# A change to a kernel

A Trainium2 kernel in raw Bass. Each change is traced through the code before it is run; then its result is given, and at the end why.

## The inputs

From the reference program:

~~~python
kernel_name = 'mk_gnn_preln_d2_gnn_r64_59b6d0'
~~~

The reference program's inputs, by name, type and shape:

~~~text
x: float32 [100000, 64]
src: int32 [50000]
dst: int32 [50000]
edge_attr_32: float32 [50000, 32]
L0_gnn_u: float32 [16, 1]
L0_gnn_W1: float32 [97, 128]
L0_gnn_b1: float32 [128]
L0_gnn_W2: float32 [128, 64]
L0_gnn_b2: float32 [64]
L1_gnn_W: float32 [64, 64]
L1_gnn_b: float32 [64]
~~~

## The kernel

This version passes the check below. Parts that the changes do not touch are left out, as marked.

~~~python
from contextlib import ExitStack
import concourse.bass as bass
from concourse import mybir
F32 = mybir.dt.float32
I32 = mybir.dt.int32
U32 = mybir.dt.uint32
U8 = mybir.dt.uint8
BF16 = mybir.dt.bfloat16
F16 = mybir.dt.float16
ALU = mybir.AluOpType
ACT = mybir.ActivationFunctionType
AX = mybir.AxisListType
P = 128
N = 100000
E = 50000
FE = 32
D = 64
HID = 128
EPS = 1e-5
COLS = 512
POS = P * COLS
BT = 4
BLK = BT * P
BLOCKS = -(-E // BLK)
PAIRS = BLOCKS // 2
STEP = 1024
UNIT = 128
PER = 8
WP = 112
CONST = (126, 127)
AHEAD = 1
REC = 66
KEY = 64
ROW = 4 * REC
GROUPS = 800
SPAN = 12
LAST = BLOCKS * PER
PAD = GROUPS * UNIT
DUMMY = STEP
ROWS = BLOCKS * STEP + DUMMY
HALF_E = E // 2
LOW = 15
SPLIT = 507 * P
LOW_TOP = SPLIT + 255
HIGH_ADD = 2 ** 16 + 256 - SPLIT
BIG = 3.4028e38
XRING = 8
HRING = 2
LEAD = 4
SP_LOADS = (6, 4)
RRING = 4
WRING = 4
ORING = 3
TAIL = 12
SRC_REC, SRC_WIN, SRC_HOT, SRC_EXP, SRC_ADD, SRC_PUT = 1, 3, 5, 6, 7, 9
DST_TAKE, DST_CONV, DST_REC, DST_WIN, DST_HOT, DST_EXP, DST_ADD, DST_PUT = 1, 2, 3, 6, 8, 9, 10, 12
assert BLOCKS % 2 == 0 and N <= BLOCKS * STEP and PAD % STEP == 0
assert HALF_E < 2 ** LOW and LOW_TOP < 255 * 256 and PAD + HIGH_ADD < 2 ** 17
assert BT * REC <= DUMMY // P * D
assert HRING * STEP <= SPAN * GROUPS // 2
def valid(n):
    return 0 <= n < BLOCKS
def build(nc, x, src, dst, edge_attr, u, W1, b1, W2, b2, W, b, src_keys, dst_keys, src_cols, dst_cols, dst_lines, out):
    T = nc.dram_tensor("node_table", [ROWS, D], F32).ap()
    rows_src = nc.dram_tensor("rows_src", [3, POS], F32).ap()
    rows_dst = nc.dram_tensor("rows_dst", [1, POS], F32).ap()
    recs = [nc.dram_tensor(f"records{s}", [(BLOCKS + 1) * BLK, REC], F32).ap() for s in range(2)]
    with ExitStack() as ctx:
        def sb(name, shape, dt=F32):
            return ctx.enter_context(nc.sbuf_tensor(name, shape, dt))
        def ps(name, shape):
            return ctx.enter_context(nc.psum_tensor(name, shape, F32))
        def sem(name):
            return ctx.enter_context(nc.semaphore(name))
        def several(name, k):
            return [sem(f"{name}_{b_}") for b_ in range(k)]
        def two(name):
            return several(name, 2)
        ident = sb("ident", [P, P])
        one = sb("one", [P, P])
        pos_i = sb("pos_i", [P, COLS], I32)
        pos_f = sb("pos_f", [P, COLS])
# ... lines 83 to 159 left out
        wrong1 = sb("wrong1", [P, 1])
        fast = sb("fast", [1, 1], I32)
        xa = [sb(f"xa{b_}", [P, BT, D]) for b_ in range(XRING)]
# ... lines 163 to 172 left out
        win = [sb(f"win{b_}", [P, 8, REC]) for b_ in range(WRING)]
# ... lines 174 to 179 left out
        mv = [sb(f"mv{b_}", [P, BT, 2]) for b_ in range(2)]
        sd = [sb(f"sd{b_}", [P, BT]) for b_ in range(2)]
        rstd = [sb(f"rstd{b_}", [P, BT]) for b_ in range(2)]
        nmr = [sb(f"nmr{b_}", [P, BT]) for b_ in range(2)]
        hn = [sb(f"hn{b_}", [P, BT, D]) for b_ in range(2)]
# ... lines 185 to 189 left out
        p_m = [ps(f"p_m{b_}", [P, BLK]) for b_ in range(2)]
# ... lines 191 to 213 left out
        s_base = sem("starts_summed")
        s_wrong = sem("wrong_counted")
        s_wsum = sem("wrong_summed")
        s_fast = sem("choice_made")
        table_ok = sem("table_ok")
        s_tail = sem("tail_filled")
        s_tt = two("to_turn")
        s_pt = two("pe_turned")
        s_pw = sem("pe_weights")
        s_flip = sem("flips_counted")
        s_keys = sem("keys_made")
        s_gi = sem("gather_indices_ready")
        s_col = sem("sorted_columns_copied")
        s_row = sem("rows_ready")
        s_rw = sem("rows_written")
        s_wts = sem("weights_ready")
        pool_blocks = sem("pool_blocks")
        pe_blocks = sem("pe_blocks")
        sp_steps = sem("sp_steps")
        s_r0 = sem("r0_ready")
        s_preset = sem("windows_preset")
        s_preset1 = sem("dst_onehots_preset")
        s_start = sem("src_starts_ready")
        gathered = several("gathered", XRING)
        rows_in = two("rows_in")
        scaled, turned, scanned, feats_ok = sem("scaled"), sem("turned"), sem("scanned"), sem("feats_ok")
        z_ok, hid_ok, m_ok = sem("z_ok"), sem("hid_ok"), sem("m_ok")
        copied, keyed = sem("records_copied"), sem("keys_copied")
        rec_out = several("rec_out", RRING)
        win_in = several("win_in", WRING)
        hot_ok, expanded, added = sem("hot_ok"), sem("expanded"), sem("added")
        d_in = [two(f"dense_in{s}") for s in range(2)]
        d_out = [several(f"dense_out{s}", ORING) for s in range(2)]
        tail_in, tail_out = sem("tail_rows_in"), sem("tail_rows_out")
        stat_ok, var_ok, sd_ok, rstd_ok = sem("stat_ok"), sem("var_ok"), sem("sd_ok"), sem("rstd_ok")
        h_ok, ht_ok, hts_ok = sem("h_ok"), sem("ht_ok"), sem("hts_ok")
        g_dense_in, g_dense_ok, g_dense_out = two("g_dense_in"), two("g_dense_ok"), two("g_dense_out")
        g_row_in, g_row_ok, g_sent = two("g_row_in"), two("g_row_ok"), two("g_sent")
        g_pad, g_dst_in, g_rows_stored = sem("g_pad"), sem("g_dst_in"), sem("g_rows_stored")
        g_edge, g_source, g_x = sem("g_edge"), sem("g_source"), sem("g_x")
        g_bits, g_high, g_row = sem("g_bits"), sem("g_high"), sem("g_row")
        g_stat, g_var, g_sd, g_rstd = sem("g_stat"), sem("g_var"), sem("g_sd"), sem("g_rstd")
        g_norm, g_h, g_ht, g_c = sem("g_norm"), sem("g_h"), sem("g_ht"), sem("g_c")
        g_agg, g_carry, g_y, g_rec, g_stored = sem("g_agg"), sem("g_carry"), sem("g_y"), sem("g_rec"), sem("g_stored")
        turn_from, moves = [], 9 * 10 // 2
        for k in range(10, 17):
            turn_from.append(moves % 2)
            moves += 1 + (k - 9)
            turn_from.append(moves % 2)
            moves += 9
# ... lines 264 to 266 left out
        def as_row(c):
            return c.rearrange("(a n) -> a n", a=1)
        def as_rows(c):
            return c.rearrange("(p j) -> p j", j=COLS)
        def win_count(k):
            return sum(16 * PER for j in range(k % WRING, k + 1, WRING))
        def delta(k):
            side, n = divmod(k, BLOCKS)
            return p_d[side][n % len(p_d[side])][:, 0:BT * D].rearrange("p (t d) -> p t d", d=D)
        tail_rows = [ka, kb, ha, hb, tm, td, nodef, gidx_f, dn_f, ds_f, ends, sign_out]
        assert len(tail_rows) == TAIL and TAIL % 2 == 0
        ringed = (PAIRS, PAIRS - TAIL // 2)
        def tail_of(m):
            return tail_rows[m - (BLOCKS - TAIL)][:, :]
        def tail_block(table, m):
            return table[STEP * m:STEP * (m + 1), :].rearrange("(p s) d -> p (s d)", p=P)
        def rows_of(table, k):
            return table[STEP * 2 * k:STEP * (2 * k + 2), :].rearrange("(b p t) d -> p b (t d)", b=2, p=P)
        def looped_rows(table, m):
            return table[bass.ds(STEP * m, STEP), :].rearrange("(q p t) d -> p q (t d)", p=P, t=2)
        def buf_rows(tile, b_=0):
            return tile[:, b_, :].rearrange("p (q r) -> p q r", q=4)
        rec_bytes = [recs[s].rearrange("e r -> (e r)").bitcast(U8) for s in range(2)]
        def window_rows(side, at):
            return rec_bytes[side][bass.ds(at, WP * ROW)].rearrange("(p b) -> p b", b=ROW)
        def rec_rows(side, n):
            return recs[side][BLK * n:BLK * (n + 1), :].rearrange("(p t) r -> p (t r)", t=BT)
        @block.sync
        def _(sp):
# ... lines 296 to 316 left out
            for t in (T, out):
                sp.dma_start(t[BLOCKS * STEP:ROWS, :].rearrange("(p c) d -> p (c d)", p=P), pad_rec[:, :]).then_inc(s_tail, 16)
            def store_row(r, tile, nth):
                sp.wait_ge(s_row, nth)
                sp.dma_start(as_rows(rows_src[r]), tile[:, :]).then_inc(s_rw, 16)
# ... lines 322 to 325 left out
            def windows(side, m):
                g = BLOCKS * side + m
                starts = start_row[side][0:1, PER * m:PER * m + SP_LOADS[side]]
                _, at = nc.values_load_multi_w_load_instructions(starts, engines=[mybir.EngineType.SP], min_val=0, max_val=E * ROW,
                                                                 skip_runtime_bounds_check_because="each start is a count of rows, lowered to its limit on the chip")
                for n in range(AHEAD + 1) if m == 0 else [min(m + AHEAD, BLOCKS - 1)]:
                    stored = BLOCKS * side + n
                    sp.wait_ge(rec_out[stored % RRING], 16 * (stored // RRING + 1))
                if side == 1 or m == BLOCKS - 1:
                    sp.wait_ge(expanded, g - WRING + 1)
                for q in range(SP_LOADS[side]):
                    sp.dma_start(win[g % WRING][0:WP, q, :].bitcast(U8), window_rows(side, at[q])).then_inc(win_in[g % WRING], 16)
            def load_dense(side, k, table):
                if k >= 2 or side == 1:
                    sp.wait_ge(added, BLOCKS * side + max(2 * k - 2, 0))
                sp.dma_start(din[k % 2][:, :, :], rows_of(table, k)).then_inc(d_in[side][k % 2], 16)
            def store_dense(side, k, table):
                sp.wait_ge(added, BLOCKS * side + 2 * k + 2)
                sp.dma_start(rows_of(table, k), dout[k % ORING][:, :, :]).then_inc(d_out[side][k % ORING], 16)
# ... lines 345 to 347 left out
            for n in range(BLOCKS + SRC_PUT + 2):
                if n == SRC_WIN:
                    sp.wait_ge(s_preset, WRING)
                    sp.wait_ge(s_tail, 64)
                    sp.wait_ge(s_start, 1)
# ... lines 353 to 365 left out
                def store_tail(m):
                    sp.wait_ge(added, BLOCKS + m + 1)
                    sp.dma_start(tail_block(out, m), tail_of(m)).then_inc(tail_out, 16)
# ... lines 369 to 381 left out
                def dense(side, table, to):
                    def step(n):
                        sp.dma_start(buf_rows(din[0]), looped_rows(table, n)).then_inc(g_dense_in[side], 16)
                        sp.wait_ge(g_dense_ok[side], n + 1)
                        sp.dma_start(looped_rows(to, n), buf_rows(dout[0])).then_inc(g_dense_out[side], 16)
                        sp.wait_ge(g_dense_out[side], 16 * (n + 1))
                        sp.sem_inc(sp_steps, 1)
                    with nc.sync.Fori(0, BLOCKS - 1) as n:
                        step(n)
                    step(BLOCKS - 1)
                def load_records(side):
                    with nc.sync.Fori(0, BLOCKS) as n:
                        sp.dma_start(rec[0][:, :, 0:D], recs[side][bass.ds(BLK * n, BLK), 0:D].rearrange("(p t) d -> p t d", t=BT)).then_inc(g_row_in[side], 16)
                        sp.wait_ge(g_sent[side], 16 * BT * (n + 1))
                        sp.sem_inc(sp_steps, 1)
# ... lines 397 to 414 left out
        def _(pool):
            g = nc.gpsimd
            step = [0]
            def link(ins):
                step[0] += 1
                ins.then_inc(s_pool, 1)
                pool.wait_ge(s_pool, step[0])
# ... lines 422 to 428 left out
            pool.wait_ge(s_numbers, 1)
            g.iota(limit_i[:, :], [[BLK, GROUPS // PER], [0, PER]], base=(AHEAD + 1) * BLK - 2 * WP, channel_multiplier=0).then_inc(s_numbers, 1)
            pool.wait_ge(s_numbers, 2)
            g.iota(node_of_i[:, :], [[1, STEP]], base=0, channel_multiplier=0).then_inc(s_numbers, 1)
            pool.wait_ge(s_numbers, 3)
            pool.wait_ge(s_keys, 1)
# ... lines 435 to 457 left out
            def gather_attr(n):
                behind = n - LEAD
                for t in range(BT):
                    if t == 0 and n >= XRING:
                        pool.wait_ge(turned, n - XRING + 1)
                    if t == 1 and valid(behind):
                        pool.wait_ge(feats_ok, behind + 1)
                    elif t == 2 and valid(behind - SRC_ADD):
                        pool.wait_ge(added, behind - SRC_ADD + 1)
                    elif t == 3 and valid(behind - SRC_HOT):
                        pool.wait_ge(hot_ok, behind - SRC_HOT + 1)
                    g.indirect_dma_start(
                        out=xa[n % XRING][:, t, 0:FE], out_offset=None, in_=edge_attr,
                        in_offset=bass.IndirectOffsetOnAxis(ap=gi[0][:, BT * n + t:BT * n + t + 1], axis=0)).then_inc(gathered[n % XRING], 16)
            def gather_x(n):
                k = BLOCKS + n
                behind = n - LEAD
                if n < XRING:
                    pool.wait_ge(turned, k - XRING + 1)
                for t in range(BT):
                    if t == 0 and valid(behind):
                        pool.wait_ge(var_ok, behind + 1)
                    elif t == 1 and valid(behind - DST_HOT):
                        pool.wait_ge(hot_ok, BLOCKS + behind - DST_HOT + 1)
                    elif t == 2 and valid(behind):
                        pool.wait_ge(h_ok, behind + 1)
                    elif t == 3 and valid(behind - DST_ADD):
                        pool.wait_ge(added, BLOCKS + behind - DST_ADD + 1)
                    g.indirect_dma_start(
                        out=xa[k % XRING][:, t, :], out_offset=None, in_=T,
                        in_offset=bass.IndirectOffsetOnAxis(ap=gi[1][:, BT * n + t:BT * n + t + 1], axis=0)).then_inc(gathered[k % XRING], 16)
            pool.wait_ge(s_gi, 1)
            for n in range(BLOCKS):
                gather_attr(n)
            for b_ in range(XRING):
                pool.wait_ge(gathered[b_], 16 * BT * len(range(b_, BLOCKS, XRING)))
            pool.wait_ge(s_base, 2)
            for r, t in enumerate(hot1):
                g.tensor_copy(t[96:P, :, :], ident[96:P, CONST[1]:CONST[1] + 1].unsqueeze(2).to_broadcast([P - 96, PER, UNIT])).then_inc(s_preset1, 1)
                pool.wait_ge(s_preset1, r + 1)
            pool.wait_ge(s_fast, 1)
# ... lines 499 to 504 left out
                def scatter(side, table):
                    with g.Fori(0, BLOCKS) as n:
                        pool.wait_ge(g_row_ok[side], n + 1)
                        pool.sem_inc(pool_blocks, 1)
                        for t in range(BT):
                            g.indirect_dma_start(
                                out=table, out_offset=bass.IndirectOffsetOnAxis(ap=stage_i[:, t:t + 1], axis=0),
                                in_=whole[:, t, :], in_offset=None, compute_op=ALU.add).then_inc(g_sent[side], 16)
                    pool.wait_ge(g_sent[side], 16 * BT * BLOCKS)
# ... lines 514 to 529 left out
        def _(act):
            s = nc.scalar
            def count_below(plane):
                for k in range(SPAN):
                    last = s.activation(sign_out[:, :], plane[:, :], ACT.Sign, bias=bound[:, k:k + 1], scale=-1.0,
                                        accum_out=signs[:, k:k + 1])
                    last.then_inc(s_signs, 1)
                    signs_n[0] += 1
                    if k < SPAN - 1:
                        act.wait_ge(s_signs, signs_n[0])
# ... lines 540 to 566 left out
            for r, t in enumerate(win):
                s.copy(t[96:P, :, 0:D], added_rows[96:P, :].unsqueeze(1).to_broadcast([P - 96, PER, D])).then_inc(s_preset, 1)
                act.wait_ge(s_preset, r + 1)
            def upper_windows(side, m):
                g = BLOCKS * side + m
                starts = start_row[side][0:1, PER * m + SP_LOADS[side]:PER * (m + 1)]
                _, at = nc.values_load_multi_w_load_instructions(starts, engines=[mybir.EngineType.Activation], min_val=0, max_val=E * ROW,
                                                                 skip_runtime_bounds_check_because="each start is a count of rows, lowered to its limit on the chip")
                for n in range(AHEAD + 1) if m == 0 else [min(m + AHEAD, BLOCKS - 1)]:
                    stored = BLOCKS * side + n
                    act.wait_ge(rec_out[stored % RRING], 16 * (stored // RRING + 1))
                if side == 1 and m < WRING or m >= BLOCKS - DST_WIN:
                    act.wait_ge(expanded, g - WRING + 1)
                for q in range(PER - SP_LOADS[side]):
                    s.dma_start(win[g % WRING][0:WP, SP_LOADS[side] + q, :].bitcast(U8), window_rows(side, at[q])).then_inc(win_in[g % WRING], 16)
            def load_rows(k):
                act.wait_ge(feats_ok, 2 * k - 2)
                for r in range(3):
                    s.dma_start(c_rows[k % 2][FE * r:FE * (r + 1), :], rows_src[r, 2 * BLK * k:2 * BLK * (k + 1)].partition_broadcast(FE)).then_inc(rows_in[k % 2], 16)
            def hidden(n):
                act.wait_ge(z_ok, n + 1)
                s.activation(hid[n % 2][:, :].rearrange("p (t n) -> p n t", n=P), p_z[n % 2][:, :].rearrange("p (n t) -> p n t", t=BT),
                             ACT.Relu, bias=bias_z[:, :]).then_inc(hid_ok, 1)
            def record(side, n):
                k = BLOCKS * side + n
                act.wait_ge(m_ok, k + 1)
                keys = s.copy(rec[k % RRING][:, :, KEY], rn[side][:, BT * n:BT * (n + 1)])
                if side == 0:
                    keys.then_inc(keyed, 1)
                else:
                    s.copy(rec[k % RRING][:, :, 0:D], delta(k)).then_inc(copied, 1)
            def store_rec(side, n):
                k = BLOCKS * side + n
                if side == 0:
                    act.wait_ge(keyed, k + 1)
                act.wait_ge(copied, k + 1)
                s.dma_start(rec_rows(side, n), rec[k % RRING][:, :, :].rearrange("p t r -> p (t r)")).then_inc(rec_out[k % RRING], 16)
            def from_columns(to, of):
                return s.copy(to[:, :].rearrange("c (n t) -> c t n", t=BT), of[:, :].rearrange("c (t n) -> c t n", n=P))
# ... lines 606 to 633 left out
            def deviation(n):
                act.wait_ge(var_ok, n + 1)
                s.activation(sd[n % 2][:, :], mv[n % 2][:, :, 1], ACT.Sqrt, bias=eps_t[:, :]).then_inc(sd_ok, 1)
            def take_turned(n):
                act.wait_ge(ht_ok, n + 1)
                s.activation(agg[n % 2][:, :], p_g[n % 2][:, 0:2 * P], ACT.Relu).then_inc(hts_ok, 1)
# ... lines 640 to 651 left out
            with act.Else():
                with s.Fori(0, BLOCKS) as n:
                    act.wait_ge(g_var, n + 1)
                    s.activation(sd[0][:, :], mv[0][:, :, 1], ACT.Sqrt, bias=eps_t[:, :]).then_inc(g_sd, 1)
                    act.wait_ge(g_norm, n + 1)
                    for t in range(BT):
# ... lines 658 to 661 left out
        def _(dve):
            step = [0]
            v = nc.vector
            def link(ins):
                step[0] += 1
                ins.then_inc(s_v, 1)
                dve.wait_ge(s_v, step[0])
# ... lines 669 to 676 left out
            def halves_first():
                link(v.tensor_scalar(half_a[:, :].rearrange("p (q n) -> p q n", n=P), flip[:, 6:7, :].to_broadcast([P, BT, P]), -0.5, 0.5, ALU.mult, ALU.add))
            def row_of_empty():
                dve.wait_ge(s_w, 192)
                link(v.scalar_tensor_tensor(bias_z[:, :], w1u[:, :], u_s[:, 0:1], b1_s[:, :], ALU.mult, ALU.add))
                v.tensor_scalar(r0[:, :], bias_z[:, :].to_broadcast([P, P]), 0.0, None, ALU.max).then_inc(s_r0, 1)
                v.tensor_scalar(relub[:, :], b_bc[:, :], 0.0, None, ALU.max)
            def weights_turned():
                dve.wait_ge(s_pw, 1)
                v.tensor_scalar(c_neg[:, :], p_g[0][:, 0:D], -1.0, None, ALU.mult)
                v.tensor_copy(wb_s[0:D, :], p_g[1][0:D, 0:D])
                for h in range(2):
                    v.tensor_copy(wd[D * h:D * (h + 1), h, :], p_g[1][D * h:D * (h + 1), 0:D])
                link(v.tensor_tensor(c_bc[:, :], p_g[0][:, 0:D], b2_bc[:, :], ALU.add))
            def positions():
                v.tensor_copy(pos_f[:, :], pos_i[:, :])
                link(v.tensor_scalar(srcs_i[:, :], pos_i[:, :], DUMMY - 1, None, ALU.bitwise_and))
                link(v.tensor_scalar(dummy_f[:, :], srcs_i[:, :], float(BLOCKS * STEP), None, ALU.add))
                link(v.tensor_scalar(next_pos[:, :], pos_f[:, :], 1.0, None, ALU.add))
            def constant_rows():
                link(v.tensor_scalar(part_f[:, :], c_bc[:, :], ident[:, CONST[0]:CONST[0] + 1], None, ALU.mult))
                link(v.scalar_tensor_tensor(added_rows[:, :], b_bc[:, :], ident[:, CONST[1]:CONST[1] + 1], part_f[:, :], ALU.mult, ALU.add))
                v.tensor_copy(rowmax[:, :], eps_t[:, :]).then_inc(s_wts, 1)
            def bounds(first_node_i):
                link(v.tensor_scalar(low_node_i[:, 0:1], first_node_i, 7, None, ALU.logical_shift_right))
                link(v.tensor_copy(low_node[:, :], low_node_i[:, 0:1]))
                link(v.tensor_scalar(bound_u[:, :], span_f[:, :], low_node[:, 0:1], None, ALU.add))
                v.tensor_scalar(bound[:, :], bound_u[:, :], float(UNIT), UNIT / 2 - 0.5, ALU.mult, ALU.add).then_inc(s_bound, 1)
            def rows_above():
                for k in range(SPAN):
                    v.tensor_scalar(above[:, k, :], group_of[:, :], bound_u[:, k:k + 1], None, ALU.is_gt)
                dve.wait_ge(s_signs, SPAN * 2)
                link(v.tensor_scalar(less[:, 1:SPAN + 1], signs[:, :], 0.5, COLS / 2, ALU.mult, ALU.add))
                v.tensor_tensor(in_group[:, :], less[:, 1:SPAN + 1], less[:, 0:SPAN], ALU.subtract).then_inc(s_above, 1)
            def dst_group_starts():
                dve.wait_ge(s_near, 1)
                dve.wait_ge(s_cast, 2)
                v.scalar_tensor_tensor(start_row[1][:, :], near_f[:, :], float(ROW), limit[:, :], ALU.mult, ALU.min)
                v.scalar_tensor_tensor(over2[:, :], near_f[:, :], float(ROW), limit[:, :], ALU.mult, ALU.is_gt)
                link(v.tensor_tensor(over[:, 0:LAST], near_f[:, 1:LAST + 1], near_f[:, 0:LAST], ALU.subtract))
                link(v.scalar_tensor_tensor(over[:, 0:LAST], over[:, 0:LAST], float(WP), over2[:, 0:LAST], ALU.is_gt, ALU.add))
                link(v.reduce_sum(wrong[0:1, 1:2], over[:, 0:LAST], AX.X))
                link(v.tensor_scalar(wrong[0:1, 5:6], near_f[:, LAST:LAST + 1], float(E), None, ALU.not_equal))
            def group_starts():
                dve.wait_ge(s_near, 2)
                v.scalar_tensor_tensor(start_row[0][:, :], start_f[:, :], float(ROW), limit[:, :], ALU.mult, ALU.min).then_inc(s_start, 1)
            def group_checks():
                last = LAST
                link(v.scalar_tensor_tensor(over2[:, :], start_f[:, :], float(ROW), limit[:, :], ALU.mult, ALU.is_gt))
                link(v.tensor_tensor(over[:, 0:last], start_f[:, 1:last + 1], start_f[:, 0:last], ALU.subtract))
                link(v.scalar_tensor_tensor(over[:, 0:last], over[:, 0:last], float(WP), over2[:, 0:last], ALU.is_gt, ALU.add))
                v.reduce_sum(wrong[0:1, 0:1], over[:, 0:last], AX.X)
                link(v.tensor_scalar(wrong[0:1, 4:5], start_f[:, last:last + 1], float(E), None, ALU.not_equal))
            def beside_turn(t):
# ... lines 731 to 750 left out
                elif t == 11:
                    positions()
            def permute(tile, up, down):
                v.tensor_scalar(tm[:, :].bitcast(I32), tile[:, :], 2 ** down - 1, up, ALU.bitwise_and, ALU.logical_shift_left)
                link(v.tensor_scalar(td[:, :].bitcast(I32), tile[:, :], down, 2 ** up - 1, ALU.logical_shift_right, ALU.bitwise_and))
                link(v.scalar_tensor_tensor(tile[:, :], tile[:, :], -1024, tm[:, :].bitcast(I32), ALU.bitwise_and, ALU.bitwise_or))
                link(v.tensor_tensor(tile[:, :], tile[:, :], td[:, :].bitcast(I32), ALU.bitwise_or))
            def encode():
                v.tensor_scalar(td[:, :], node_i[:, :], 2.0, float(HIGH_ADD - LOW_TOP), ALU.mult, ALU.add)
                link(v.tensor_scalar(ka[:, :], node_i[:, :], -1.0, float(LOW_TOP), ALU.mult, ALU.add))
                link(v.scalar_tensor_tensor(tm[:, :], node_i[:, :], float(SPLIT), td[:, :], ALU.is_ge, ALU.mult))
                link(v.tensor_tensor(kb[:, :].bitcast(I32), ka[:, :], tm[:, :], ALU.add))
                link(v.scalar_tensor_tensor(ka[:, :].bitcast(I32), kb[:, :].bitcast(I32), LOW, low_i[:, :], ALU.logical_shift_left, ALU.bitwise_or))
                link(v.tensor_scalar(kb[:, :], ka[:, :], psign[:, :], None, ALU.mult))
            def pairs(tile, d):
                w = tile[:, :].rearrange("p (n t d) -> p n t d", t=2, d=d)
                return w[:, :, 0, :], w[:, :, 1, :]
            def mirror(tile, m):
                w = tile[:, :].rearrange("p (n m) -> p n m", m=m)
                return w[:, :, 0:m // 2], w[:, :, m // 2:m][:, :, ::-1]
            def sort(to_turn, turned_by, beside=lambda t: None):
# ... lines 772 to 775 left out
                def finish(ins, last):
                    if last:
                        ins.then_inc(to_turn, 1)
                    else:
                        link(ins)
                def exchange(view, arg, of=None, last=False):
                    lo, hi = view(keys[0] if of is None else of, arg)
                    to_lo, to_hi = view(keys[1], arg)
                    if of is not None:
                        link(v.tensor_copy(to_hi, hi))
                        hi = to_hi
                    v.tensor_tensor(to_lo, lo, hi, ALU.max)
                    finish(v.tensor_tensor(to_hi, lo, hi, ALU.min), last)
                    keys.reverse()
                def exchange_halves(d, of=None, half_of=None, last=False, turned_next=False):
# ... lines 791 to 801 left out
                    step[0] += 1
                    v.tensor_tensor(apart, hlo, hhi, ALU.subtract).then_inc(s_v, 1)
                    v.tensor_tensor(to_lo, lo, hi, ALU.max)
                    v.tensor_tensor(to_hi, lo, hi, ALU.min)
# ... lines 806 to 840 left out
            def to_columns(tile, turned_):
                return v.tensor_copy(tile[:, :].rearrange("c (n t) -> c t n", t=BT),
                                     turned_[:, :].rearrange("c (t n) -> c t n", n=P))
            def decode(side):
                link(v.tensor_scalar(srcs_i[:, :], sorted_in[:, :].bitcast(I32), 2 ** LOW - 1, None, ALU.bitwise_and))
                link(v.scalar_tensor_tensor(gidx_f[:, :], half_a[:, :], float(HALF_E), srcs_i[:, :], ALU.mult, ALU.add))
                v.tensor_scalar(gidx_f[:, :], gidx_f[:, :], float(E - 1), None, ALU.min).then_inc(s_tt[side], 1)
                link(v.tensor_scalar(node_i[:, :].bitcast(U32), sorted_in[:, :].bitcast(U32), LOW, None, ALU.logical_shift_right))
                v.tensor_scalar(nodef[:, :], node_i[:, :], -1.0, float(LOW_TOP), ALU.mult, ALU.add)
# ... lines 850 to 857 left out
            def prepare(side, ka, kb):
# ... lines 859 to 875 left out
                if side == 0:
# ... lines 877 to 879 left out
                    link(v.scalar_tensor_tensor(kb[:, :], ka[:, :], -1.0, next_pos[:, :], ALU.mult, ALU.add))
                    v.reciprocal(ha[:, :], kb[:, :]).then_inc(s_tt[side], 1)
                    dve.wait_ge(s_tt[side], 19)
                    v.tensor_scalar(hb[:, :], ha[:, :], -1.0, 1.0, ALU.mult, ALU.add).then_inc(s_row, 1)
                link(v.tensor_tensor(ka[:, :], nodef[:, :], dummy_f[:, :], ALU.subtract))
                v.tensor_tensor(ka[:, :], ka[:, :], ends[:, :], ALU.mult)
                link(v.scalar_tensor_tensor(kb[:, :], nodef[:, :], 1.0, ends[:, :], ALU.add, ALU.mult))
# ... lines 887 to 896 left out
            decode(0)
            link(v.tensor_copy(low_node_i[:, 1:2], nodef[:, 0:1]))
            bounds(low_node_i[:, 1:2])
            prepare(0, sorted_in, spare)
            link(v.memset(carry[:, :], 0.0))
            def scale_attr(n):
                dve.wait_ge(gathered[n % XRING], 16 * BT * (n // XRING + 1))
                v.tensor_tensor(xa[n % XRING][:, :, FE:2 * FE], xa[n % XRING][:, :, 0:FE],
                                share[:, BT * n:BT * (n + 1)].unsqueeze(2).to_broadcast([P, BT, FE]), ALU.mult).then_inc(scaled, 1)
            def scans(n):
                dve.wait_ge(turned, n + 1)
                if n % 2 == 0:
                    dve.wait_ge(rows_in[n // 2 % 2], 48 * (n // 4 + 1))
                if n >= 1:
                    dve.wait_ge(feats_ok, n)
                f, c, at = feats[n % 2], c_rows[n // 2 % 2], BLK * (n % 2)
                first = carry[:, 0:1] if n == 0 else feats[(n - 1) % 2][:, BLK - 1:BLK]
                v.tensor_tensor_scan(f[0:64, :], c[0:64, at:at + BLK], p_g[n % 2][0:64, :], first[0:64],
                                     ALU.mult, ALU.add)
                v.tensor_tensor_scan(f[64:96, :], c[64:96, at:at + BLK], p_g[n % 2][0:32, :], first[64:96],
                                     ALU.min, ALU.max).then_inc(feats_ok, 1)
            def onehots(side, m):
                k = BLOCKS * side + m
                if side == 1 and m < HRING:
                    dve.wait_ge(s_preset1, HRING)
                elif side == 1:
                    dve.wait_ge(expanded, k - HRING + 1)
                dve.wait_ge(win_in[k % WRING], win_count(k))
                v.scalar_tensor_tensor(hots[side][m % HRING][0:WP, :, :],
                                       win[k % WRING][0:WP, :, KEY:KEY + 1].to_broadcast([WP, PER, UNIT]), -float(STEP * m),
                                       node_of[0:WP, :].rearrange("p (s n) -> p s n", n=UNIT), ALU.add, ALU.is_equal).then_inc(hot_ok, 1)
            def add_dense(side, m):
                k, pair_, b_ = BLOCKS * side + m, m // 2, m % 2
                dve.wait_ge(expanded, k + 1)
                if pair_ >= ringed[side]:
                    if m == 2 * ringed[side]:
                        dve.wait_ge(tail_in, 16 * TAIL)
                    v.scalar_tensor_tensor(tail_of(m), p_e[side][m % len(p_e[side])][:, :], 0.0, tail_of(m),
                                           ALU.max, ALU.add).then_inc(added, 1)
                    return
                if b_ == 0:
                    dve.wait_ge(d_in[side][pair_ % 2], 16 * (pair_ // 2 + 1))
                    if pair_ >= ORING:
                        dve.wait_ge(d_out[side][pair_ % ORING], 16 * (pair_ // ORING))
                to = p_e[side][m % len(p_e[side])]
                if side == 0:
                    ins = v.tensor_tensor(dout[pair_ % ORING][:, b_, :], to[:, :], din[pair_ % 2][:, b_, :], ALU.add)
                else:
                    ins = v.scalar_tensor_tensor(dout[pair_ % ORING][:, b_, :], to[:, :], 0.0, din[pair_ % 2][:, b_, :], ALU.max, ALU.add)
                ins.then_inc(added, 1)
            def less_constant(n):
                dve.wait_ge(m_ok, n + 1)
                v.tensor_tensor(rec[n % RRING][:, :, 0:D], delta(n), c_neg[:, :].unsqueeze(1).to_broadcast([P, BT, D]), ALU.add).then_inc(copied, 1)
            dve.wait_ge(s_cast, 2)
            dve.wait_ge(s_near, 1)
            dve.wait_ge(s_col, 1)
            scale_attr(0)
            scale_attr(1)
            for n in range(BLOCKS + SRC_ADD):
                if valid(n):
                    scans(n)
                if valid(n - SRC_ADD):
                    add_dense(0, n - SRC_ADD)
                if valid(n + 2):
                    scale_attr(n + 2)
                if valid(n - SRC_HOT):
                    onehots(0, n - SRC_HOT)
                if valid(n - SRC_REC):
                    less_constant(n - SRC_REC)
                if n == 1:
                    rows_above()
                if n == 9:
                    dve.wait_ge(s_dcols, 16)
                    permute(gi[1], 3, 7)
                    v.tensor_copy(rowmax[:, :], eps_t[:, :]).then_inc(s_drows, 1)
                if n == 3:
                    group_starts()
                if n == 10:
                    dst_group_starts()
                if n == 13:
                    group_checks()
                if n == 15:
                    v.reduce_sum(wrong1[:, :], wrong[:, :], AX.X).then_inc(s_wrong, 1)
                if n == 17:
                    dve.wait_ge(s_wsum, 1)
                    v.tensor_scalar(fast[:, :], p_m[1][0:1, 0:1], 0.0, None, ALU.is_equal).then_inc(s_fast, 1)
            dve.wait_ge(table_ok, 1)
            dve.wait_ge(s_fast, 1)
            links = step[0]
            with dve.If(dve.value_load(fast[0:1, 0:1], min_val=0, max_val=1)):
                def moments(n):
                    k = BLOCKS + n
                    dve.wait_ge(gathered[k % XRING], 16 * BT * (k // XRING + 1))
                    for t in range(BT):
                        last = v.bn_stats(stat[n % 2][:, t, :], xa[k % XRING][:, t, :])
                    last.then_inc(stat_ok, 1)
                    dve.wait_ge(stat_ok, n + 1)
                    for t in range(BT):
                        last = v.bn_aggr(mv[n % 2][:, t, :], stat[n % 2][:, t, :])
                    last.then_inc(var_ok, 1)
                def normalize(n):
                    dve.wait_ge(sd_ok, n + 1)
                    v.reciprocal(rstd[n % 2][:, :], sd[n % 2][:, :]).then_inc(rstd_ok, 1)
                    dve.wait_ge(rstd_ok, n + 1)
                    for t in range(BT):
                        last = v.tensor_scalar(hn[n % 2][:, t, :], xa[(BLOCKS + n) % XRING][:, t, :], mv[n % 2][:, t, 0:1], rstd[n % 2][:, t:t + 1],
                                               ALU.subtract, ALU.mult)
                    last.then_inc(h_ok, 1)
                for n in range(BLOCKS + DST_ADD):
                    if valid(n):
                        moments(n)
                    if valid(n - DST_HOT):
                        onehots(1, n - DST_HOT)
                    if valid(n):
                        normalize(n)
                    if valid(n - DST_ADD):
                        add_dense(1, n - DST_ADD)
            with dve.Else():
                step[0] = links
                dve.wait_ge(s_col, 2)
                def dense(side, row):
                    def step(n):
                        dve.wait_ge(g_dense_in[side], 16 * (n + 1))
                        v.tensor_tensor(dout[0][:, 0, :].rearrange("p (q d) -> p q d", d=D),
                                        din[0][:, 0, :].rearrange("p (q d) -> p q d", d=D),
                                        row[:, :].unsqueeze(1).to_broadcast([P, 2 * BT, D]), ALU.add).then_inc(g_dense_ok[side], 1)
                        dve.wait_ge(g_dense_out[side], 16 * (n + 1))
                        v.tensor_copy(rowmax[:, :], eps_t[:, :])
                    with v.Fori(0, BLOCKS - 1) as n:
                        step(n)
                    step(BLOCKS - 1)
                def stage_rows(side):
                    with v.Fori(0, BLOCKS) as n:
                        dve.wait_ge(g_row_in[side], 16 * (n + 1))
                        v.tensor_copy(whole[:, :, :], rec[0][:, :, 0:D])
                        v.tensor_copy(stage_i[:, :], sx[:, bass.ds(BT * n, BT)]).then_inc(g_row_ok[side], 1)
                        dve.wait_ge(g_sent[side], 16 * BT * (n + 1))
                        v.tensor_copy(rowmax[:, :], eps_t[:, :])
# ... lines 1035 to 1048 left out
                with v.Fori(0, BLOCKS) as n:
# ... lines 1050 to 1053 left out
                    dve.wait_ge(g_bits, n + 1)
                    v.scalar_tensor_tensor(srow_a[:, :], source_i[:, :], -STEP, srow_a[:, :], ALU.bitwise_and, ALU.bitwise_or).then_inc(g_high, 1)
                    dve.wait_ge(g_high, n + 1)
                    v.tensor_tensor(source_i[:, :], srow_a[:, :], srow_b[:, :], ALU.bitwise_or).then_inc(g_row, 1)
# ... lines 1058 to 1066 left out
                    dve.wait_ge(g_sd, n + 1)
                    v.reciprocal(rstd[0][:, :], sd[0][:, :]).then_inc(g_rstd, 1)
                    dve.wait_ge(g_rstd, n + 1)
                    v.scalar_tensor_tensor(nmr[0][:, :], mv[0][:, :, 0], -1.0, rstd[0][:, :], ALU.mult, ALU.mult).then_inc(g_norm, 1)
                    dve.wait_ge(g_ht, n + 1)
                    v.tensor_copy(rowmax[:, :], eps_t[:, :])
# ... lines 1073 to 1078 left out
                    v.scalar_tensor_tensor(whole[:, :, :], p_m[0][:, 0:BT * D].rearrange("p (t d) -> p t d", d=D), 0.0,
                                           relub[:, :].unsqueeze(1).to_broadcast([P, BT, D]),
                                           ALU.max, ALU.subtract).then_inc(g_rec, 1)
                    dve.wait_ge(g_stored, 16 * (n + 1))
                    v.tensor_copy(rowmax[:, :], eps_t[:, :])
# ... lines 1084 to 1087 left out
        def _(pe):
# ... lines 1089 to 1091 left out
            def turn(to, of):
                for q in range(BT):
                    last = tr(to[:, q * P:(q + 1) * P], of[:, q * P:(q + 1) * P], ident[:, :])
                return last
            def turn_columns(to, of):
                for t in range(BT):
                    last = tr(to[:, t * P:(t + 1) * P], of[:, t::BT], ident[:, :])
                return last
            def sum_starts(side, nth):
                pe.wait_ge(s_above, nth)
                for h, row in enumerate(p_s[side]):
                    for k in range(SPAN):
                        last = mm(row[0:1, 0:400], in_group[:, k:k + 1], above[:, k, 400 * h:400 * (h + 1)],
                                  start=k == 0, stop=k == SPAN - 1)
                last.then_inc(s_base, 1)
            def sort_turns(to_turn, turned_by, between):
                for t, which in enumerate(turn_from):
                    pe.wait_ge(to_turn, t + 1)
                    last = turn(p_t, key_tiles[which])
                    if t == 13:
                        last = turn(p_u, hb)
                    last.then_inc(turned_by, 1)
                    between(t)
            def between_turns(t):
                if t == 7:
                    sum_starts(1, 1)
                elif t == 5:
                    pe.wait_ge(s_r0, 1)
                    mm(p_g[0][:, 0:D], r0[:, :], w2_s[:, :], start=True, stop=True)
                    tr(p_g[1][:, 0:D], w_s[:, :], ident[0:D, 0:D]).then_inc(s_pw, 1)
            def index_turns(side):
                pe.wait_ge(s_tt[side], 15)
                turn_columns(p_t, gidx_f).then_inc(s_pt[side], 1)
                pe.wait_ge(s_tt[side], 16)
                mm(p_u[:, 258:259], shifted[:, 0:P], side_out[:, 0:1], start=True, stop=True)
                mm(p_u[:, 259:260], shifted[:, 2:P + 2], side_out[:, 1:2], start=True, stop=True).then_inc(s_pt[side], 1)
            sort_turns(s_tt[0], s_pt[0], between_turns)
            index_turns(0)
            pe.wait_ge(s_tt[0], 17)
            tr(p_u[0:1, 0:P], rowmax[:, :], ident[:, :]).then_inc(s_pt[0], 1)
            pe.wait_ge(s_tt[0], 18)
            mm(p_u[:, 256:257], pmax[0:1, 0:P], one[0:1, 0:1], start=True, stop=True).then_inc(s_pt[0], 1)
            pe.wait_ge(s_tt[0], 19)
            turn_columns(p_u, ha).then_inc(s_pt[0], 1)
# ... lines 1136 to 1140 left out
            def turn_attr(n):
                if n == 1:
                    pe.wait_ge(s_col, 2)
                pe.wait_ge(scaled, n + 1)
                for t in range(BT):
                    last = tr(p_g[n % 2][0:2 * FE, t::BT], xa[n % XRING][:, t, :], ident[:, :])
                last.then_inc(turned, 1)
            def layer1(n):
                pe.wait_ge(feats_ok, n + 1)
                mm(p_z[n % 2][:, :], w1_s[:, :], feats[n % 2][:, :], start=True, stop=True).then_inc(z_ok, 1)
            def layer2(n):
                pe.wait_ge(hid_ok, n + 1)
                if n >= 1:
                    pe.wait_ge(copied, n)
                for t in range(BT):
                    last = mm(p_m[0][:, D * t:D * (t + 1)], hid[n % 2][:, P * t:P * (t + 1)], w2_s[:, :], start=True, stop=True)
                last.then_inc(m_ok, 1)
            def expand(side, m):
                k = BLOCKS * side + m
                ring = p_e[side]
                to = ring[m % len(ring)]
                if side == 1 or m >= 2:
                    pe.wait_ge(added, max(k - len(ring) + 1, BLOCKS * side))
                stream(to, BLK)
                pe.wait_ge(hot_ok, k + 1)
                for s in range(PER):
                    last = mm(to[:, D * s:D * (s + 1)], hots[side][m % HRING][:, s, :], win[k % WRING][:, s, 0:D], start=True, stop=True)
                last.then_inc(expanded, 1)
            def stream(bank, width):
                mm(bank[:, 0:width], one[:, :], one[:, :].unsqueeze(1).to_broadcast([P, width // P, P]), start=True, stop=True)
            turn_attr(0)
            for n in range(BLOCKS + SRC_EXP):
                if valid(n + 1):
                    turn_attr(n + 1)
                if n == 2:
                    sum_starts(0, 2)
                if n == 17:
                    pe.wait_ge(s_wrong, 1)
                    mm(p_m[1][0:1, 0:1], wrong1[:, 0:1], one[:, 0:1], start=True, stop=True).then_inc(s_wsum, 1)
                if valid(n - SRC_EXP):
                    expand(0, n - SRC_EXP)
                if valid(n - 1):
                    layer2(n - 1)
                if valid(n):
                    layer1(n)
            pe.wait_ge(s_fast, 1)
            with pe.If(pe.value_load(fast[0:1, 0:1], min_val=0, max_val=1)):
                def turn_h(n):
                    pe.wait_ge(h_ok, n + 1)
                    for h in range(2):
                        last = tr(p_g[n % 2][:, P * h:P * (h + 1)], hn[n % 2][:, 2 * h:2 * h + 2, :].rearrange("p t d -> p (t d)"), ident[:, :])
                    last.then_inc(ht_ok, 1)
                def conv(n):
                    k = BLOCKS + n
                    pe.wait_ge(hts_ok, n + 1)
                    pe.wait_ge(copied, max(k - 1, BLOCKS))
                    for h in range(2):
                        last = mm(p_d[1][n % 2][:, P * h:P * (h + 1)], agg[n % 2][:, P * h:P * (h + 1)], wd[:, :, :].rearrange("p t d -> p (t d)"),
                                  start=True, stop=True)
                    last.then_inc(m_ok, 1)
                for n in range(BLOCKS + DST_EXP):
                    if valid(n - DST_EXP):
                        expand(1, n - DST_EXP)
                    if valid(n - DST_EXP) and valid(n - DST_EXP + 1):
                        pe.wait_ge(added, max(BLOCKS + n - DST_EXP + 1 - len(p_e[1]) + 1, BLOCKS))
# ... lines 1206 to 1226 left out
_INS = ['x', 'src', 'dst', 'edge_attr_32', 'L0_gnn_u', 'L0_gnn_W1', 'L0_gnn_b1', 'L0_gnn_W2', 'L0_gnn_b2',
        'L1_gnn_W', 'L1_gnn_b']
def kernel(**inputs):
# ... lines 1230 to 1237 left out
    def halves(a):
        t = _np.full((2, POS // 2), PAD, _np.int32)
        t[:, :HALF_E] = a.reshape(2, HALF_E)
        return t.reshape(P, COLS)
    def lines(a, fill):
        t = _np.full(POS, fill, _np.int32)
        t[:E] = a
        return t.reshape(P, COLS)
    def columns(a, fill):
        return _np.ascontiguousarray(lines(a, fill).reshape(P, P, BT).transpose(1, 0, 2)).reshape(P, COLS)
# ... lines 1248 to 1252 left out
    for name, a in laid.items():
        arrays[f"in_{name}_dram"] = a
        args.append(nc.dram_tensor(f"in_{name}_dram", a.shape, _mybir.dt.from_np(a.dtype), kind="ExternalInput").ap())
    args.append(nc.dram_tensor("out_dram", (ROWS, D), _mybir.dt.float32, kind="ExternalOutput").ap())
# ... lines 1257 to 1261 left out
~~~

## The check

Each version is built for the chip and then run in the instruction-level simulator with its race detector on. The run must end, and the outputs must be finite and agree with the reference within bounds. A version can fail by a data race, a semaphore race, a deadlock, NaN or inf, wrong values, a read of memory that it has not written, or a refusal by the build. The simulator fills memory that was never written with NaN and refuses most reads of bytes that still belong to an earlier tile. The race detector takes semaphore waits and drains, with what follows from them, as order. Queue order serves between TensorE's matmuls and transposes, except in the row-tile case below; on another engine it does not order a compute instruction's write after an earlier compute instruction's read, whatever the distance. It also counts as data races, when nothing orders them, two engines on one PSUM bank and 32-partition quadrant, reads included; two matmuls from different row tiles of one tiling mode into one bank and quadrant; and two Pool instructions in which different Q7 cores both read or both write the same 16 partitions, the cores being counted from each operand's start partition. A wait on an engine's compute instruction covers its earlier compute instructions. Most reads of SBUF or PSUM bytes last written under another tensor's name are refused, padding included.

## Change 1, to the kernel above

~~~diff
--- before.py
+++ after.py
@@ -54,6 +54,7 @@
 TAIL = 12
 SRC_REC, SRC_WIN, SRC_HOT, SRC_EXP, SRC_ADD, SRC_PUT = 1, 3, 5, 6, 7, 9
 DST_TAKE, DST_CONV, DST_REC, DST_WIN, DST_HOT, DST_EXP, DST_ADD, DST_PUT = 1, 2, 3, 6, 8, 9, 10, 12
+KEY_AT, RSTD_AT = 416, 448
 assert BLOCKS % 2 == 0 and N <= BLOCKS * STEP and PAD % STEP == 0
 assert HALF_E < 2 ** LOW and LOW_TOP < 255 * 256 and PAD + HIGH_ADD < 2 ** 17
 assert BT * REC <= DUMMY // P * D
@@ -239,6 +240,7 @@
         scaled, turned, scanned, feats_ok = sem("scaled"), sem("turned"), sem("scanned"), sem("feats_ok")
         z_ok, hid_ok, m_ok = sem("z_ok"), sem("hid_ok"), sem("m_ok")
         copied, keyed = sem("records_copied"), sem("keys_copied")
+        keys_up = sem("window_keys_in_psum")
         rec_out = several("rec_out", RRING)
         win_in = several("win_in", WRING)
         hot_ok, expanded, added = sem("hot_ok"), sem("expanded"), sem("added")
@@ -915,15 +917,21 @@
                                      ALU.mult, ALU.add)
                 v.tensor_tensor_scan(f[64:96, :], c[64:96, at:at + BLK], p_g[n % 2][0:32, :], first[64:96],
                                      ALU.min, ALU.max).then_inc(feats_ok, 1)
+            def key_at(k):
+                return p_m[1][0:WP, KEY_AT + PER * (k % 2):KEY_AT + PER * (k % 2 + 1)]
+            def keys_to_psum(side, m):
+                k = BLOCKS * side + m
+                dve.wait_ge(win_in[k % WRING], win_count(k))
+                v.tensor_copy(key_at(k), win[k % WRING][0:WP, :, KEY]).then_inc(keys_up, 1)
             def onehots(side, m):
                 k = BLOCKS * side + m
                 if side == 1 and m < HRING:
                     dve.wait_ge(s_preset1, HRING)
                 elif side == 1:
                     dve.wait_ge(expanded, k - HRING + 1)
-                dve.wait_ge(win_in[k % WRING], win_count(k))
+                dve.wait_ge(keys_up, k + 1)
                 v.scalar_tensor_tensor(hots[side][m % HRING][0:WP, :, :],
-                                       win[k % WRING][0:WP, :, KEY:KEY + 1].to_broadcast([WP, PER, UNIT]), -float(STEP * m),
+                                       key_at(k).unsqueeze(2).to_broadcast([WP, PER, UNIT]), -float(STEP * m),
                                        node_of[0:WP, :].rearrange("p (s n) -> p s n", n=UNIT), ALU.add, ALU.is_equal).then_inc(hot_ok, 1)
             def add_dense(side, m):
                 k, pair_, b_ = BLOCKS * side + m, m // 2, m % 2
@@ -957,6 +965,8 @@
                     scans(n)
                 if valid(n - SRC_ADD):
                     add_dense(0, n - SRC_ADD)
+                if valid(n - SRC_HOT):
+                    keys_to_psum(0, n - SRC_HOT)
                 if valid(n + 2):
                     scale_attr(n + 2)
                 if valid(n - SRC_HOT):
@@ -977,7 +987,6 @@
                     group_checks()
                 if n == 15:
                     v.reduce_sum(wrong1[:, :], wrong[:, :], AX.X).then_inc(s_wrong, 1)
-                if n == 17:
                     dve.wait_ge(s_wsum, 1)
                     v.tensor_scalar(fast[:, :], p_m[1][0:1, 0:1], 0.0, None, ALU.is_equal).then_inc(s_fast, 1)
             dve.wait_ge(table_ok, 1)
@@ -996,13 +1005,16 @@
                     last.then_inc(var_ok, 1)
                 def normalize(n):
                     dve.wait_ge(sd_ok, n + 1)
-                    v.reciprocal(rstd[n % 2][:, :], sd[n % 2][:, :]).then_inc(rstd_ok, 1)
+                    up = p_m[1][:, RSTD_AT + BT * (n % 2):RSTD_AT + BT * (n % 2 + 1)]
+                    v.reciprocal(up, sd[n % 2][:, :]).then_inc(rstd_ok, 1)
                     dve.wait_ge(rstd_ok, n + 1)
                     for t in range(BT):
-                        last = v.tensor_scalar(hn[n % 2][:, t, :], xa[(BLOCKS + n) % XRING][:, t, :], mv[n % 2][:, t, 0:1], rstd[n % 2][:, t:t + 1],
-                                               ALU.subtract, ALU.mult)
+                        last = v.scalar_tensor_tensor(hn[n % 2][:, t, :], xa[(BLOCKS + n) % XRING][:, t, :], mv[n % 2][:, t, 0:1],
+                                                      up[:, t:t + 1].to_broadcast([P, D]), ALU.subtract, ALU.mult)
                     last.then_inc(h_ok, 1)
                 for n in range(BLOCKS + DST_ADD):
+                    if valid(n - DST_HOT):
+                        keys_to_psum(1, n - DST_HOT)
                     if valid(n):
                         moments(n)
                     if valid(n - DST_HOT):
~~~

### Trace

**Step 1. The hunks in order.**
- Constants: `KEY_AT, RSTD_AT = 416, 448`, columns of `p_m[1]`.
- A semaphore `keys_up`.
- `keys_to_psum` copies the window keys, [112, 8], into `p_m[1]` columns 416..423 or 424..431 by parity of k. `onehots` waits on `keys_up` and reads that PSUM copy instead of `win`.
- The side 0 vector loop calls `keys_to_psum(0, n - SRC_HOT)` between `add_dense` and `scale_attr`.
- The line `if n == 17:` is deleted, so `dve.wait_ge(s_wsum, 1)` and the write of `fast` join the n == 15 block.
- `normalize` puts the reciprocal in `p_m[1]` columns 448..451 or 452..455 and uses `scalar_tensor_tensor` with it as a broadcast tensor.
- The side 1 loop calls `keys_to_psum(1, n - DST_HOT)` first in each trip.

**Step 2. Sizes and operand rules.** A bank holds 512 fp32 columns, and the highest column used is 455. The key copy writes F32 to PSUM from SBUF, a 4-byte write as the Trainium skill's PSUM page demands. `onehots` has one PSUM tensor input, `key_at(k)`, and one SBUF input, `node_of`. `normalize` has `xa` in SBUF and `up` in PSUM, with `mv` as pointer scalar. At most one tensor input comes from PSUM in each, so the rule against two holds. The broadcast shapes are [112, 8, 128] and [128, 64], matching their outputs.

**Step 3. Who writes the keys before they are read?** `onehots` for k waits `keys_up` at k + 1. `keys_up` rises by one per `keys_to_psum`, in the order k = 0, 1, 2 and so on, and the call for k stands before `onehots` for k in both loops. At side 0, n = 5: copy k = 0, then wait for 1. At side 1, n = 8: copy k = 98, then wait for 99. BLOCKS is ceil(50000 / 512) = 98, so this count agrees. The copy waits `win_in` at `win_count(k)`, the wait that was moved out of `onehots`, so the window bytes have landed.

**Step 4. Can a copy overwrite keys still being read?** The copy for k reuses the columns of k - 2. At side 0, n = 7, the copy is k = 2 and the earlier reader is `onehots(0, 0)`. `add_dense(0, 0)` comes first in that trip and waits `expanded` at 1; `expand(0, 0)` waited `hot_ok` at 1, so the read is over. At n = 15 the copy is k = 10 and `add_dense(0, 8)` gives the same order for k = 8. At side 1, the copy of m follows, in the previous trip, a wait for the copy of m - 1, which was issued after `onehots(1, m - 2)`. A wait on an engine's compute instruction covers its earlier compute instructions. The reuse is ordered even in the last trips.

**Step 5. The reciprocal slot.** `normalize(n)` reuses the columns read by `normalize(n - 2)`. Between them `normalize(n - 1)` waits on its own `rstd_ok`, raised after the n - 2 reads. That closes the reuse.

**Step 6. The moved wait.** Does the PE reach its `s_wsum` increment while the vector queue is held at n == 15? The vector queue now does:

`v.reduce_sum(wrong1[:, :], wrong[:, :], AX.X).then_inc(s_wrong, 1)`
`dve.wait_ge(s_wsum, 1)`

The PE still has `if n == 17:` with `pe.wait_ge(s_wrong, 1)` and the matmul that does `.then_inc(s_wsum, 1)`. It must finish its trips 15 and 16 and the front of trip 17 first.

Vector state on reaching the wait:
- `scans(0)` to `scans(15)` issued: `feats_ok` can reach 16.
- `scale_attr(0)`, `scale_attr(1)`, then `scale_attr(n + 2)` through n = 15, which is `scale_attr(17)`: `scaled` can reach 18.
- `onehots(0, 0)` to `onehots(0, 10)`: `hot_ok` can reach 11.
- `less_constant(14)`: `copied` can reach 15.
- `add_dense(0, 8)`: `added` can reach 9.

PE trip 15: `turn_attr(16)` needs `scaled` 17, available. `expand(0, 9)` needs `hot_ok` 10, available. `layer2(14)` needs `hid_ok` 15 and `copied` 14, available. `layer1(15)` needs `feats_ok` 16, available.

PE trip 16: `turn_attr(17)` needs `scaled` 18, available. `expand(0, 10)` needs `hot_ok` 11, available; its `added` threshold depends on the length of `p_e[0]`, which is left out. `layer2(15)` needs `copied` 15, available. `layer1(16)` has `pe.wait_ge(feats_ok, n + 1)`, which is 17. The 17th increment comes from `scans(16)`, in vector trip 16, behind the wait for `s_wsum`.

So the PE stops at `layer1(16)` at the latest, before trip 17.

**Step 7. Is there a way round?** If `layer1(16)` were passed, trip 17 opens with `turn_attr(18)`, which waits `scaled` at 19, and `scale_attr(18)` is also in vector trip 16. Two separate waits close the cycle. The printed PE code raises `s_wsum` only in its n == 17 block, and no other printed line raises it. `feats_ok` and `scaled` are raised only by the vector functions `scans` and `scale_attr`.

**Step 8. Was the old placement live?** At vector n = 17, `scans(17)` and `scale_attr(19)` have been issued, so `feats_ok` can reach 18 and `scaled` 20. PE trip 16 passes, and trip 17 needs `scaled` 19 before the sum. The two-trip distance was what let the PE get there, and no counterpart on the PE was moved.

**Step 9. Bank conflicts in `p_m[1]` before the stop.** The vector engine writes and reads it from n = 5. In the printed side 0 code, `layer2` writes `p_m[0]`, and the only PE write into `p_m[1]` is the n == 17 sum, which is never reached. The banks of `p_e`, `p_s` and `p_d` are left out, so a conflict through them cannot be shown. On side 1, `conv` writes `p_d[1]`; if that ring held `p_m[1]`, key copies could collide, but that phase lies beyond the stop.

**Step 10. Weighing.** The cycle is certain on every schedule: the vector queue waits for `s_wsum`, the PE waits for `feats_ok` 17 before it can raise it, and that increment is queued behind the vector wait. It depends on no data. A bank race in `p_m[1]` is only possible, resting on lines not printed, and mostly later. The forecast is a deadlock in the source-side loop.

Verdict before the run: it deadlocks (chance of passing: 2 in 100).

### Result

The version deadlocked.

~~~text
DeadlockException: Deadlock detected!
simulate(): machine quiescent with 41 timeline(s) still parked — deadlock:
  core 0 I-12348: parked on SemWait { wait: SyncWait { sync_type: semaphore, id: 120, ant_name: Some("wrong_summed"), wait_mode: sem_ge_imm, wait_value: Some(1), wait_reg: None }, receive_overhead_ns: 7 }
  core 0 I-17366: parked on SemWait { wait: SyncWait { sync_type: semaphore, id: 156, ant_name: Some("feats_ok"), wait_mode: sem_ge_imm, wait_value: Some(17), wait_reg: None }, receive_overhead_ns: 29 }
  core 0 I-391: parked on SemWait { wait: SyncWait { sync_type: semaphore, id: 173, ant_name: Some("added"), wait_mode: sem_ge_imm, wait_value: Some(10), wait_reg: None }, receive_overhead_ns: 0 }
[cut]
~~~

## Trying a fix

Step 6 found it: `wrong_summed` 1 is the vector wait, `feats_ok` 17 is `layer1(16)`. At its place at the front of a trip, the sum belongs in PE trip 16: the front of trip 15 precedes `layer2(14)`, which `less_constant(14)` needs. Restoring vector `n == 17` would let the sum race key accesses to `p_m[1]`.

~~~diff
--- before.py
+++ after.py
@@ -1187,5 +1187,5 @@
                 if n == 2:
                     sum_starts(0, 2)
-                if n == 17:
+                if n == 16:
                     pe.wait_ge(s_wrong, 1)
                     mm(p_m[1][0:1, 0:1], wrong1[:, 0:1], one[:, 0:1], start=True, stop=True).then_inc(s_wsum, 1)
~~~

PE trip 15 needs `feats_ok` 16, and the front of trip 16 needs `scaled` 18; both are raised before the vector wait. The sum then follows `s_wrong`, which covers key accesses through k = 10, and the held vector queue starts no later one. The remaining risk is side 1: if the left-out `p_d[1]` or `p_e[1]` holds `p_m[1]`, its matmuls race with keys or reciprocals. Passing is somewhat more likely than not. Chance of passing: 60 in 100.

The patched version passed the check.

The run confirms the cure in the simulator; the patched version was not run on a chip. It keeps the whole change and adds no wait, and the vector queue still waits in its n == 15 block for the sum. "`feats_ok` 17 is `layer1(16)`" is only likely: `gather_attr(20)` also waits for 17, and the message names no engine. Side 1's bank risk did not show; the race from restoring `n == 17` was not run.

## Why change 1 failed

The deciding rule is in the code: a queue cannot pass its own wait, so every increment that the other engine needs from this queue before it answers must be issued ahead of that wait. Before the change, the vector wait at n == 17 stood behind `scans(16)` and `scale_attr(18)`. A chip would hang as well, since the Trainium skill's page on debugging hangs names unsatisfiable semaphore waits as a cause; that is not run.

The trace in hindsight. Step 6 decided it, with step 7 adding the second closed wait. Recounted, both hold, as does step 8's account of the old placement. Step 9 left open whether bank conflicts in `p_m[1]` come through rings not printed. The patched version keeps the key and reciprocal columns there and passed, so the checker finds none, the rest being left-out lines. Step 6 left the `added` threshold of `expand(0, 10)` open; it did not matter, because trip 17 is closed either way.

To carry over. When a wait in an unrolled software pipeline moves to an earlier trip, list every wait the other engine must pass before its matching increment, and count whether the increments issued before the moved wait suffice.
